# A change to a kernel

A Trainium2 kernel in raw Bass. Each change is traced through the code before it is run; then its result is given, and at the end why.

## The inputs

The reference program's inputs, by name, type and shape:

~~~text
x: float32 [3125, 128]
src: int32 [100000]
dst: int32 [100000]
edge_attr_64: float32 [100000, 64]
edge_type_16: int32 [100000]
L0_gnn_We1: float32 [320, 32]
L0_gnn_be1: float32 [32]
L0_gnn_We2: float32 [32, 128]
L0_gnn_be2: float32 [128]
L0_gnn_Wn1: float32 [256, 64]
L0_gnn_bn1: float32 [64]
L0_gnn_Wn2: float32 [64, 128]
L0_gnn_bn2: float32 [128]
L1_gnn_W: float32 [128, 128]
L1_gnn_a_src: float32 [4, 32]
L1_gnn_a_tgt: float32 [4, 32]
L2_gnn_W: float32 [128, 128]
L2_gnn_a_left: float32 [16, 8]
L2_gnn_a_right: float32 [16, 8]
L2_gnn_bias: float32 [128]
L3_gnn_bases: float32 [8, 128, 128]
L3_gnn_coefficients: float32 [16, 8]
L3_gnn_w_self: float32 [128, 128]
~~~

## The kernel

This version passes the check below. Parts that the changes do not touch are left out, as marked.

~~~python
import math
from contextlib import ExitStack
from itertools import chain
import concourse.bass as bass
from concourse import mybir
ALU = mybir.AluOpType
ACT = mybir.ActivationFunctionType
AX = mybir.AxisListType
F32 = mybir.dt.float32
I32 = mybir.dt.int32
BF16 = mybir.dt.bfloat16
SP, DVE, ACTE, PEE = mybir.EngineType.SP, mybir.EngineType.DVE, mybir.EngineType.Activation, mybir.EngineType.PE
F16 = mybir.dt.float16
P = 128
N_NODES = 3125
N_BINS = -(-N_NODES // P)
N_ROWS = N_BINS * P
FULL = N_NODES // P
LAST = N_NODES - FULL * P
D = 128
# ... lines 21 to 23 left out
TILES = 4
BLOCK = TILES * P
HALF_TILES = TILES // 2
HALF = HALF_TILES * P
UNROLL = 16
GROUP = 8
WIDE = 2 * GROUP
N_FULL = -(-N_EDGES // HALF)
N_MAIN = -(-N_EDGES // BLOCK)
N_EXTRA = N_BINS - 1
N_BLOCKS = N_MAIN + N_EXTRA // 2
N_HALVES = 2 * N_BLOCKS
# ... lines 36 to 39 left out
N_REL, N_BASES = 16, 8
HID1, HID2 = 32, 64
IN_D = EDGE_D + HID1
# ... lines 43 to 45 left out
WORDS = 1024
N_TILES = N_BLOCKS * TILES
KEY_BIT, INDEX_BIT = 18, 2
LAST_WORD = 0x7F000000
SRC_AT = 12
CHUNK = 5
LEVELS = P.bit_length() - 1
MIXED = IN_TURN = list(range(N_BLOCKS))
def real_halves(o):
    return [h for h in range(2) if o >= N_MAIN or 2 * o + h < N_FULL]
def real_tiles(o):
    return [t for t in range(TILES) if t // HALF_TILES in real_halves(o) and (o < N_MAIN or t % HALF_TILES == 0)]
def half_width(o):
    return P if o >= N_MAIN else HALF
def tile_slice(o):
    tiles = real_tiles(o)
    return slice(0, tiles[-1] + 1, HALF_TILES if o >= N_MAIN else 1)
# ... lines 63 to 85 left out
        self.eng, self.sem, self.n = eng, sem, 0
    def do(self, ins):
        self.n += 1
        ins.then_inc(self.sem, 1)
        self.eng.wait_ge(self.sem, self.n)
# ... lines 91 to 104 left out
    def sem(self, name):
        self.taken.append(self.nc.alloc_semaphore(name=f"{self.tag}_s_{name}"))
        return self.taken[-1]
# ... lines 108 to 207 left out
        ins = v.tensor_single_scalar(p_i[:, bit:bit + 1], p_i[:, 0:1], bit, ALU.logical_shift_right)
# ... lines 209 to 261 left out
def relation_weights(v, g, s_in, s_wall):
    v.wait_ge(s_in, 32)
    per_base = g.coef[:].rearrange("p (r b) -> p r b", b=N_BASES)
    wide, n = [D, 4, D], 0
    for r in range(0, N_REL, 4):
        wall = g.wall[:, r:r + 4, :]
        for b in range(N_BASES):
            ge(v, s_wall, n)
            v.tensor_tensor(g.part[:] if b else wall, g.bases[:, b, :].unsqueeze(1).broadcast_to(wide),
                            per_base[:, r:r + 4, b:b + 1].broadcast_to(wide), ALU.mult).then_inc(s_wall, 1)
            n += 1
            yield
            if b:
                v.wait_ge(s_wall, n)
                v.tensor_tensor(wall, wall, g.part[:], ALU.add).then_inc(s_wall, 1)
                n += 1
                yield
# ... lines 279 to 281 left out
        half = size // 2
# ... lines 283 to 286 left out
        here, there = there, here
# ... lines 288 to 308 left out
    here, there = g.words_in[:].bitcast(F32), g.words[:].bitcast(F32)
# ... lines 310 to 323 left out
def merged_rows(v, g, s_mrg, s_swap):
    here, there = g.words[:].bitcast(F32), g.words_in[:].bitcast(F32)
    scratch = g.H[:].rearrange("p a f -> p (a f)")
    other, turned = scratch[:, 0:WORDS], scratch[:, WORDS:2 * WORDS]
    n = swaps = 0
    for level in range(1, LEVELS + 1):
        for bit in range(level - 1, -1, -1):
            if bit == level - 1:
                own, far = g.sign[:, level:level + 1], g.less_sign[:, level:level + 1]
            else:
                own = far = g.turn_sign[:, bit:bit + 1]
            yield
            yield
            swaps += len(partners(2 ** bit))
            v.wait_ge(s_swap, 16 * swaps)
            v.tensor_scalar(turned, other, far, None, ALU.mult).then_inc(s_mrg, 1)
            n += 1
            v.wait_ge(s_mrg, n)
            v.scalar_tensor_tensor(there, here, own, turned, ALU.mult, ALU.min).then_inc(s_mrg, 1)
            n += 1
            here, there = there, here
        yield
        v.wait_ge(s_mrg, n)
        v.tensor_scalar(there, here, g.sign[:, 0:1], None, ALU.mult).then_inc(s_mrg, 1)
        n += 1
        here, there = there, here
        step = WORDS // 2
        while step:
            yield
            for _ in exchange(v, s_mrg, n, here, there, WORDS, step, False):
                pass
            n += 1
            here, there, step = there, here, step // 2
def swap_rows(sp, g, s_mrg, s_out, s_swap):
    here, there = g.words, g.words_in
# ... lines 359 to 375 left out
SORT_K = N_MAIN // 2
# ... lines 377 to 387 left out
        ins = v.scalar_tensor_tensor(sort.pick[:, a % PICKS, :], sort.rank[:], sort.base[0:SORT_P, a:a + 1],
                                     sort.in_bin[0], ALU.add, ALU.mult)
# ... lines 390 to 392 left out
    for n, half in enumerate(HALVES):
# ... lines 394 to 397 left out
        for n, half in enumerate(HALVES):
# ... lines 399 to 414 left out
def opening(nc, g, args, edges_dram, rec_d_dram):
    with Core(nc, "ord") as c:
        sort = Shared()
# ... lines 418 to 420 left out
        sort.bin_i = c.sb("bin_i", [SORT_P, SORT_J], I32)
        sort.bin_f, hot = c.sb("bin_f", [SORT_P, SORT_J], BF16), c.sb("hot", [SORT_P, SORT_J])
        sort.in_bin = [c.sb(f"in_bin{n}", [SORT_P, SORT_J], BF16)[:] for n in range(4)]
        sort.rank = c.sb("rank", [SORT_P, SORT_J], F16)
        pos_i = c.sb("pos_i", [SORT_P, SORT_J], I32)
        spare = c.sb("spare", [SORT_K, 12 * BLOCK + 1], I32)[:]
# ... lines 427 to 429 left out
        sort.pick = c.sb("pick", [SORT_P, PICKS, SORT_J])
        sort.counts = c.sb("counts", [SORT_P, N_BINS + 1])
        sort.blocks_i = c.sb("blocks_i", [P, N_BINS], I32)
        sort.upto, sort.base, sort.step = (c.sb(n, [P, N_BINS]) for n in ("upto", "base", "step"))
        sort.past, sort.cols = c.sb("past", [N_BINS, EXTRA]), c.sb("cols", [N_BINS, 1])
        sort.blocks, sort.odd, sort.start_f = g.ends, g.odd, c.sb("start_f", [P, N_EXTRA])
        bins_f = c.sb("bins_f", [P, N_HALVES])
# ... lines 437 to 439 left out
        ht, stage = c.sb("ht", [D, N_ROWS]), c.sb("stage", [P, N_BINS, HID1])
        eps = c.sb("eps", [P, 1])
        sort.p_pos, sort.p_total, sort.p_tab = (c.ps(n) for n in ("pos", "total", "tab"))
        sort.p_place = [sort.p_pos, sort.p_tab]
        p_t, p_m = [c.ps(f"t{n}") for n in range(2)], [c.ps(f"m{n}") for n in range(3)]
        sort.p_before = p_t[0]
# ... lines 446 to 451 left out
        turn, s_x = c.sems("turn", 4), c.sems("x", N_BINS // CHUNK)
# ... lines 453 to 542 left out
        def _(v):
# ... lines 544 to 567 left out
            def keep_nodes(n):
                bins = groups[n]
                here, wide = slice(bins[0], bins[-1] + 1), [P, len(bins), IN_D]
# ... lines 571 to 651 left out
        def _(gp):
# ... lines 653 to 663 left out
            with gp.If(unsorted > 0):
# ... lines 665 to 669 left out
                gp.iota(slot_no, pattern=[[1, BLOCK]], base=0, channel_multiplier=0).then_inc(s_slot, 1)
# ... lines 671 to 677 left out
def source_tables(v, ch, g, sort, turn, bins_f, s_cnt):
    v.wait_ge(s_cnt, 1)
    yield from block_tables(v, ch, g, sort, turn, g.bin_s, bins_f, g.start_s)
    yield ch.do(v.tensor_scalar(g.shift_s[:], bins_f[:], float(-P), 1.0 - P, ALU.mult, ALU.add))
THREE = [range(a, min(a + 3, N_BINS)) for a in range(0, N_BINS, 3)]
def span(bins):
    return slice(bins[0], bins[-1] + 1)
class Norm:
    def __init__(self, nc, c, g, layer):
        self.g, self.layer = g, layer
        self.stats, self.mv = c.sb("stats", [P, N_BINS, 6]), c.sb("mv", [P, N_BINS, 2])
        self.eps = c.sb("eps", [P, 1])
        self.s_own, self.s_fin, self.s_var, self.s_std, self.s_rstd, self.s_h = (
            c.sem(n) for n in "own fin var std rstd h".split())
    def begin(self, v):
        g = self.g
        self.ch = Chain(v, self.s_own)
        v.memset(self.eps[:], EPS)
        if self.layer > 1:
# ... lines 697 to 699 left out
            sums = g.acc[:, :, 0:self.heads * (self.f + 1)].rearrange("p a (h f) -> p a h f", h=self.heads)
            self.sums, total = sums, sums[:, :, :, self.f]
            self.ch.do(v.scalar_tensor_tensor(self.den, total, 0.0, total, ALU.is_equal, ALU.add))
            self.ch.do(v.reciprocal(self.den, self.den))
    def residual(self, v, n):
        g, ch, here = self.g, self.ch, span(THREE[n])
        if self.layer == 1:
            for a in THREE[n]:
                ins = v.scalar_tensor_tensor(g.X[:, a, :], g.bn2[:], g.acc[:, a, D:D + 1], g.X[:, a, :],
                                             ALU.mult, ALU.add)
# ... lines 710 to 718 stand in the diff
                                      self.den[:, a, :].unsqueeze(2).broadcast_to([P, self.heads, self.f]), ALU.mult)
            ch.do(ins)
            ch.do(v.tensor_tensor(g.X[:, here, :], g.X[:, here, :], g.TMP[:, here, :], ALU.add))
        v.sem_inc(self.s_fin, 1)
    def scan(self, v, n):
        for a in THREE[n]:
            ins = v.bn_stats(self.stats[:, a, :], self.g.X[:, a, :])
        self.ch.do(ins)
        for a in THREE[n]:
            ins = v.bn_aggr(self.mv[:, a, :], self.stats[:, a, :])
        ins.then_inc(self.s_var, 1)
    def deviation(self, act, n):
        act.wait_ge(self.s_var, n + 1)
        here = span(THREE[n])
        act.activation(self.g.std[:, here], self.mv[:, here, 1], ACT.Sqrt, bias=self.eps[:]).then_inc(self.s_std, 1)
    def scales(self, v, n):
        here = span(THREE[n])
        v.wait_ge(self.s_std, n + 1)
        self.ch.do(v.reciprocal(self.g.var[:, here], self.g.std[:, here]))
        v.scalar_tensor_tensor(self.g.mu[:, here], self.mv[:, here, 0], -1.0, self.g.var[:, here],
                               ALU.mult, ALU.mult).then_inc(self.s_rstd, 1)
    def apply(self, act, n):
        g = self.g
        act.wait_ge(self.s_rstd, n + 1)
        for a in THREE[n]:
            ins = act.activation(g.H[:, a, :], g.X[:, a, :], ACT.Relu, bias=g.mu[:, a:a + 1], scale=g.var[:, a:a + 1])
        ins.then_inc(self.s_h, 1)
    def clear(self, gp):
        for n, bins in enumerate(THREE):
            gp.wait_ge(self.s_fin, n + 1)
            gp.memset(self.g.acc[:, span(bins), :], 0.0)
def turn_three(pe, g, norm, p_t, n, s_tc, s_t):
    pe.wait_ge(norm.s_h, n + 1)
# ... lines 752 to 754 left out
    mm.then_inc(s_t, 1)
def keep_three(act, ht, p_t, n, s_t, s_tc):
    bins = THREE[n]
    act.wait_ge(s_t, n + 1)
    act.copy(ht[:, bins[0] * P:(bins[-1] + 1) * P], p_t[n % len(p_t)][:, 0:len(bins) * P]).then_inc(s_tc, 1)
def attention_nodes(nc, g, layer, tables):
    heads = 4 if layer == 1 else 8
    f, wide = D // heads, D + 2 * heads
    with Core(nc, f"n{layer}") as c:
        norm = Norm(nc, c, g, layer)
        ht, w = c.sb("ht", [D, N_ROWS]), c.sb("w", [D, wide])
        prod = c.sb("prod", [D, 2, heads, f])
        whole = c.sb("stage", [P, N_BINS, tables.shape[-1]])
        stage = whole[:, :, 0:heads * (f + 1)].rearrange("p a (h f) -> p a h f", h=heads)
        p_t, p_m, p_w = [c.ps(f"t{i}") for i in range(2)], [c.ps(f"m{i}") for i in range(2)], c.ps("w")
        s_t, s_tc, s_w, s_wc, s_m, s_mc, s_row, s_one, s_prod = (
# ... lines 771 to 773 left out
        def _(v):
# ... lines 775 to 778 left out
            rows = g.a1 if layer == 1 else g.a2
# ... lines 780 to 834 left out
        def _(sp):
            if layer == 1:
                sp.wait_ge(s_one, 1)
            rows = tables.rearrange("(a n) f -> n a f", a=N_BINS)
# ... lines 839 to 845 left out
def ge(eng, sem, value):
    if isinstance(value, int) and value <= 0:
        return
    eng.wait_ge(sem, value)
AT_ONCE = 4
def halves_of(nc, engine, table, order, most):
# ... lines 852 to 856 left out
    def two(k):
# ... lines 858 to 860 left out
        at = o % AT_ONCE * 2
# ... lines 862 to 874 left out
def gather_stage(gp, offsets, row, table, s_free, s_g, order, ready=None):
# ... lines 876 to 883 left out
def source_of(g, word=0):
# ... lines 885 to 887 left out
    own, more, at = c.sb("own", [P, N_BINS]), c.sb("more", [P, N_EXTRA]), c.sb("at", [P, N_EXTRA])
# ... lines 889 to 897 left out
def edge_mlp(nc, g, args, edge_attr, edges_dram, rec_d_dram):
    with Core(nc, "mlp") as c:
        hot = [c.sb(f"hot{b}", [P, TILES, P]) for b in range(RING)]
# ... lines 901 to 919 left out
        s_loc, s_hot_t, s_q, s_neg, s_ord, s_res, s_src = (
            c.sem(n) for n in "loc hot_t q neg ord res src".split())
# ... lines 922 to 1031 left out
        def _(pe):
# ... lines 1033 to 1041 left out
            def sides(k):
                wide = half_width(MIXED[k])
                return [(n, slice(n * HALF, n * HALF + wide), p_h2[n * HID2:(n + 1) * HID2, 0:wide]) for n in range(2)]
            def firsts(k):
                wide = half_width(MIXED[k])
# ... lines 1047 to 1082 left out
            def mm_nm(k, q, b):
# ... lines 1084 to 1086 left out
                for t in range(2):
                    for n in range(2):
                        if n * HALF_TILES + t not in real_tiles(MIXED[k]):
                            continue
                        rows = slice(n * HID2, (n + 1) * HID2)
# ... lines 1092 to 1105 left out
        def _(v):
# ... lines 1107 to 1125 left out
            def make_hot(k, q, b):
                v.wait_ge(s_loc, k + 1)
                ge(v, s_sum, k - (RING - 1))
                tick(v, s_tick)
                for t in real_tiles(MIXED[k]):
                    ins = v.tensor_scalar(hot[b % RING][:, t, :], g.iota[:],
                                          g.rec_d[:, MIXED[k] * TILES + t, 1:2].bitcast(F32), None, ALU.is_equal)
                ins.then_inc(s_hot, 1)
# ... lines 1134 to 1151 left out
RING = 4
# ... lines 1153 to 1161 left out
def bring_aims(sp, dst, starts, aim, o, s_aim):
    if o >= N_MAIN:
        for h, start in starts(o):
            sp.dma_start(aim[:, h * HALF:h * HALF + P], dst[bass.ds(start, P)].partition_broadcast(P)).then_inc(s_aim, 16)
    else:
        n = min(BLOCK, N_EDGES - o * BLOCK)
        sp.dma_start(aim[:, 0:n], dst[o * BLOCK:o * BLOCK + n].partition_broadcast(P)).then_inc(s_aim, 32)
def add_sum(nc, v, g, bin_of, p_sum, width, ring, s_sum, s_acc, s_tick):
    bins = halves_of(nc, DVE, bin_of, MIXED, N_BINS - 1)
    def fn(k, q, b):
# ... lines 1172 to 1174 left out
        v.wait_ge(s_sum, k + 1)
        for h, a in both:
            ge(v, s_acc, 2 * k + h)
            there = g.acc[:, bass.ds(a, 1), 0:width]
            v.tensor_tensor(there, there, half_sum(bank, h, width).unsqueeze(1), ALU.add).then_inc(s_acc, 3 - len(both) if h == 0 else 1)
    return fn
WORD_RUNS = [(n, min(n + 32, EXTRA)) for n in range(0, EXTRA, 32)]
DECODED_FIRST, DECODE_EVERY = 3, 12
def word_run(g, n):
# ... lines 1184 to 1192 stand in the diff
    at = {SUMMED_AT + CHUNKS * e: e for e in range(EARLY)}
    rest = iter(range(EARLY, N_BLOCKS))
# ... lines 1195 to 1217 stand in the diff
        ht = g.rec_d[:].rearrange("p a w -> p (a w)").bitcast(F32)[:, 0:N_ROWS]
        ring, banks = 3, 4
        stage = c.sb("stage", [P, ring, N_REL * D])
        sort = Shared()
        sort.blocks_i = c.sb("blocks_i", [P, N_BINS], I32)
        sort.blocks, sort.upto, sort.step = (c.sb(n, [P, N_BINS]) for n in ("blocks", "upto", "step"))
        sort.past, sort.cols = c.sb("past", [N_BINS, EXTRA]), c.sb("cols", [N_BINS, 1])
        sort.odd, sort.start_f = c.sb("odd", [P, N_EXTRA]), c.sb("start_f", [P, N_EXTRA])
        bins_f = c.sb("bins_f", [P, N_HALVES])
        hot = [c.sb(f"hot{b}", [P, TILES, P]) for b in range(HOTS)]
# ... lines 1228 to 1242 stand in the diff
        bank = [p_acc[:, n * 512:(n + 1) * 512] for n in range(len(fours))]
        p_m, p_t, sort.p_total, sort.p_pos = bank[0:banks], bank[4:5], bank[5], bank[6]
        s_v, s_t, s_tc, s_w, s_wc, s_m, s_mc, s_ma, s_cnt, s_in, s_row, s_node_i, s_early, s_tabs = (
# ... lines 1246 to 1253 stand in the diff
        def decoded(o):
# ... lines 1255 to 1275 stand in the diff
                if bins[0] < last:
                    sp.dma_start(out[bins[0] * P:last * P, :].rearrange("(a b) f -> b a f", b=P),
                                 g.X[:, bins[0]:last, :]).then_inc(s_o, 16)
            sp.dma_start(out[FULL * P:N_NODES, :], g.X[0:LAST, FULL, :]).then_inc(s_o, 16)
            sp.wait_ge(s_o, 16 * len(fours))
            sp.wait_ge(s_row, 48)
        @block.gpsimd
        def _(gp):
# ... lines 1284 to 1289 stand in the diff
                                          bass.IndirectOffsetOnAxis(node_i[:, at:at + 1], axis=0)).then_inc(s_early, 16)
            for n in range(ring):
                gp.wait_ge(s_out[n], 16 * len(range(n, N_BINS, ring)))
            for r, o in enumerate(REST):
                if r >= UNROLL:
                    gp.wait_ge(s_sum, ORDER.index(REST[r - UNROLL]) + 1)
                gp.wait_ge(s_ix, decoded(o))
                for t in real_tiles(o):
                    at = o * TILES + t
                    gp.indirect_dma_start(row[r % UNROLL][:, t, :], None, tables,
                                          bass.IndirectOffsetOnAxis(g.index[:, at:at + 1], axis=0)
# ... lines 1301 to 1310 stand in the diff
                for part in range(4):
# ... lines 1312 to 1321 stand in the diff
            starts = starts_of(nc, ACTE, g.start_s)
            for o in range(N_MAIN, N_BLOCKS):
                for h, start in starts(o):
# ... lines 1325 to 1335 stand in the diff
            pe.matmul(sort.p_total[:, 0:N_BINS], g.ones[0:SORT_P, :], g.counts[:], start=True, stop=True).then_inc(s_cnt, 1)
            turn_three(pe, g, norm, p_t, 0, s_tc, s_t)
            pe.wait_ge(s_wc, 1)
            def product(a, part):
                if a:
                    vector = by_vector(a - 1, part)
                    pe.wait_ge(s_mc if vector else s_ma, copies(vector, a - 1, part))
# ... lines 1343 to 1345 left out
            for a in range(N_BINS):
                pe.wait_ge(s_tc, a // 3 + 1)
                for part in range(4):
                    product(a, part)
                if a % 3 == 1 and a // 3 + 1 < len(THREE):
                    turn_three(pe, g, norm, p_t, a // 3 + 1, s_tc, s_t)
                if a == TURNS_AT:
                    table_turns(pe, g, sort, turn)
                if a == SUMS_AT:
                    table_sums(pe, g, sort, turn)
# ... lines 1356 to 1362 stand in the diff
            rest_bins, early_bins = (halves_of(nc, PEE, g.bin_s, ORDER, N_BINS - 1) for _ in range(2))
            def mm_sum(k):
                o = ORDER[k]
                both = (early_bins if o < EARLY else rest_bins)(k)
                pe.wait_ge(s_hot, k + 1)
                if o < EARLY:
                    pe.wait_ge(s_part, (CHUNKS - 1) * (o + 1))
                    here = early[o]
                else:
                    r = o - EARLY
                    pe.wait_ge(s_g[r % UNROLL], landed(REST, r))
# ... lines 1374 to 1379 left out
                mm.then_inc(s_sum, 1)
            def chunk(n):
                e, i = divmod(n, CHUNKS)
                if i == 0:
                    pe.wait_ge(s_early, 16 * TILES * (e + 1))
                    ge(pe, s_part, (CHUNKS - 1) * e)
                    for t in range(TILES):
                        mm = pe.transpose(p_x[:, t * P:(t + 1) * P], early[e][:, t, :], g.ident[:])
                else:
                    t, side = divmod(i - 1, 2)
                    pe.wait_ge(s_turned, e + 1)
                    ge(pe, s_part, (CHUNKS - 1) * e + i - 1)
                    mm = pe.matmul(p_x[:], turned[:, e % 2, t * P:(t + 1) * P],
                                   bases[:, 4 * side:4 * side + 4, :].rearrange("i b o -> i (b o)"), start=True, stop=True)
# ... lines 1394 to 1399 stand in the diff
        def _(v):
            ch = Chain(v, s_v)
# ... lines 1402 to 1428 stand in the diff
                        v.wait_ge(s_m, banks * a + part + 1)
                        if first and a >= ring:
# ... lines 1431 to 1441 stand in the diff
                    v.wait_ge(s_word[-1], 16 * N_EXTRA)
                    halves, tiles = slice(EXTRA, N_HALVES), slice(HALF_TILES * EXTRA, HALF_TILES * N_HALVES, HALF_TILES)
                    each = 1
                else:
                    v.wait_ge(s_word[n], 16)
                    halves, each = slice(*WORD_RUNS[n]), HALF_TILES
                    tiles = slice(HALF_TILES * halves.start, HALF_TILES * halves.stop)
                v.tensor_scalar(g.index[:, tiles], g.word[:, tiles], INDEX_BIT, 0xFFFF, ALU.logical_shift_right,
                                ALU.bitwise_and).then_inc(s_ix, 1)
                v.tensor_single_scalar(number[:, tiles], g.word[:, tiles], KEY_BIT, ALU.logical_shift_right).then_inc(s_node, 1)
                v.wait_ge(s_node, i + 1)
                wide = [P, halves.stop - halves.start, each]
# ... lines 1454 to 1475 stand in the diff
                    share, part = g.mixes[:, e * TILES + t, b:b + 1], p_x[:, j * D:(j + 1) * D]
                    if b == 0:
                        ins = v.tensor_scalar(there, part, share, None, ALU.mult)
                    else:
                        ins = v.scalar_tensor_tensor(there, part, share, there, ALU.mult, ALU.add)
                    if j < 3:
                        mixed.do(ins)
                ins.then_inc(s_part, 1)
# ... lines 1484 to 1494 stand in the diff
            for bins in fours:
                here = span(bins)
                v.tensor_tensor(g.X[:, here, :], g.X[:, here, :], p_acc[:, bins[0] * D:(bins[-1] + 1) * D].rearrange(
                    "p (a f) -> p a f", f=D), ALU.add).then_inc(s_sums, 1)
def three_parts(v, ch, parts, rest, x):
    ch.do(v.tensor_copy(parts[:, :, 0, :], x))
    ch.do(v.tensor_tensor(rest, x, parts[:, :, 0, :], ALU.subtract))
# ... lines 1502 to 1504 left out
def softmax_sum(nc, g, args):
    H, f = 4, D // 4
    W = H * (f + 1)
    ROW = W + H
    LANES = GROUP * H
    cells = [P, GROUP, TILES, H]
    with Core(nc, "gat") as c:
        rows = c.sb("row", [P, WIDE, TILES, ROW])
        aim = [c.sb(f"aim{b}", [P, BLOCK], I32) for b in range(RING)]
        hot_t = [c.sb(f"hot_t{b}", [P, BLOCK], BF16) for b in range(RING)]
        hot = [c.sb(f"hot{b}", [P, TILES, P]) for b in range(4)]
        gap = [c.sb(f"gap{b}", [P, TILES, P]) for b in range(2)]
        tgt = [c.sb(f"tgt{b}", [P, 2, 3 * H], BF16) for b in range(WIDE)]
        parts, rest = c.sb("parts", [P, N_BINS, 3, H], BF16), c.sb("rest", [P, N_BINS, H])
        s_split, s_term, s_twice, s_begun, s_least, s_old = (c.sem(n) for n in "split term twice begun least old".split())
        raw, low, score, less = (c.sb(n, [P, 2, TILES, GROUP, H]) for n in "raw low score less".split())
        local = c.sb("local", [P, 2, TILES, GROUP, H])
# ... lines 1522 to 1524 left out
        sums = c.sb("sums", [P, 2, 2 * GROUP, ROW])
        most = g.H[:].rearrange("p a f -> p (a f)")[:, 0:(N_HALVES + 1) * H].rearrange("p (n h) -> p n h", h=H)
# ... lines 1527 to 1529 left out
        p_t, p_wgt, p_fade = c.ps("t"), c.ps("wgt"), c.ps("fade")
# ... lines 1531 to 1535 left out
        s_g, s_aim, s_tick = c.sems("g", WIDE), c.sems("aim", RING), c.sem("tick")
# ... lines 1537 to 1574 left out
        def _(act):
# ... lines 1576 to 1604 left out
            def measure_gap(k, q, b):
                ge(act, s_hot, k - 1)
                tick(act, s_tick)
                for t in real_tiles(k):
                    ins = act.activation(gap[b % 2][:, t, :], g.iota[:], ACT.Square, scale=-1.0,
                                         bias=g.rec_d[:, bass.ds(k * TILES + t, 1), 1].bitcast(F32))
                ins.then_inc(s_gap, 1)
            def make_hot(k, q, b):
                act.wait_ge(s_gap, k + 1)
                ge(act, s_sum, k - 3)
                act.activation(hot[b % 4][:], gap[b % 2][:], ACT.Relu, scale=-1.0, bias=1.0).then_inc(s_hot, 1)
            def keep_sum(k, q, b):
                act.wait_ge(s_sum, k + 1)
                ge(act, s_acc, 2 * (k - (WIDE - 1)))
                at = b % GROUP * 2
                act.copy(sums[:, side(b), at:at + 2, :], p_sum[b % 2][:].rearrange("p (h w) -> p h w", h=2)[:, :, 0:ROW]).then_inc(s_kept, 1)
            def begin_extra(k, n, b, q):
                if k - (GROUP - 1) <= N_MAIN <= k:
                    act.wait_ge(s_most, known(n) + 1)
                    for at in range(0, N_EXTRA, 2 * AT_ONCE):
# ... lines 1625 to 1627 left out
                        for j, end in enumerate(ends, at):
                            ins = act.activation(begun[:, j:j + 1, :], most[:, bass.ds(end, 1), :], ACT.Relu,
                                                 scale=fresh[:, j:j + 1])
# ... lines 1631 to 1638 left out
        def _(pe):
# ... lines 1640 to 1661 left out
            def back(k, n, b, q):
                ge(pe, s_wgt, n)
                pe.wait_ge(s_top, n + 1)
                for side_at, lane_from in enumerate((lane_top, lane_mark)):
                    for t in range(TILES):
                        at = (side_at * TILES + t) * LANES
# ... lines 1668 to 1681 left out
        def _(v):
# ... lines 1683 to 1717 left out
            def tops(k, n, b, q):
                v.wait_ge(s_laned, n + 1)
                ge(v, s_back, n)
                joined, node, far = (x.rearrange("l (h e) -> l h e", h=2) for x in (same[:, 0:BLOCK], lane_loc, p_loc[0:LANES, :]))
# ... lines 1722 to 1736 left out
            def message(k, q, b):
                v.wait_ge(s_wgt, 2 * q + side(b) + 1)
                part = rows[:, b, :, 0:W].rearrange("p t (h f) -> p t h f", h=H)
# ... lines 1740 to 1746 left out
            def fades(k, n, b, q):
# ... lines 1748 to 1768 left out
                v.tensor_tensor(old, most[:, here, :], keep.unsqueeze(2).broadcast_to([P, 2 * GROUP, H]), ALU.mult).then_inc(s_old, 1)
# ... lines 1770 to 1777 left out
            def scale(k, n, b, q):
# ... lines 1779 to 1781 left out
                part = sums[:, side(b), :, 0:W].rearrange("p i (h f) -> p i h f", h=H)
                v.tensor_tensor(part, part, fade[:, side(b), 1].unsqueeze(3).broadcast_to([P, 2 * GROUP, H, f + 1]),
                                ALU.mult).then_inc(s_scaled, 1)
            bins = halves_of(nc, DVE, g.bin_d, IN_TURN, N_BINS - 1)
            def add(k, q, b):
# ... lines 1787 to 1790 left out
                for h, a in both:
# ... lines 1792 to 1794 left out
                    there = g.acc[:, bass.ds(a, 1), 0:W]
                    split = there.rearrange("p a (h f) -> p (a h) f", h=H)
                    v.tensor_tensor(kept.rearrange("p (h f) -> p h f", h=H), split,
                                    fade[:, side(b), 0, i].unsqueeze(2).broadcast_to([P, H, f + 1]),
                                    ALU.mult).then_inc(s_mul, last)
                    v.wait_ge(s_mul, n + 1)
                    v.tensor_tensor(there, kept.unsqueeze(1), sums[:, side(b), i, 0:W].unsqueeze(1), ALU.add).then_inc(s_acc, last)
# ... lines 1802 to 1807 stand in the diff
    with Core(nc, "att") as c:
        hot = [c.sb(f"hot{b}", [P, TILES, P]) for b in range(UNROLL)]
        row = [c.sb(f"row{b}", [P, TILES, heads, f + 1]) for b in range(UNROLL)]
        hot_t = [c.sb(f"hot_t{b}", [P, BLOCK]) for b in range(2)]
        tgt = [c.sb(f"tgt{b}", [P, 2, T]) for b in range(UNROLL)]
        val = [c.sb(f"val{b}", [P, TILES, heads]) for b in range(UNROLL)]
        p_hot = [c.ps(f"hot{b}") for b in range(2)]
        p_t = [c.ps(f"t{b}") for b in range(2)]
        p_sum = [c.ps(f"sum{b}") for b in range(2)]
        p_iota, p_wgt = c.ps("iota"), c.ps("wgt")
        iota, wgt = p_iota[:, 0:P], p_wgt[:, 0:TILES * heads].rearrange("p (t h) -> p t h", t=TILES)
        s_g, s_tick = c.sems("g", UNROLL), c.sem("tick")
        (s_hot, s_turn, s_turned, s_tgt, s_t, s_read, s_val, s_wgt, s_msg, s_sum, s_acc) = (
            c.sem(n) for n in "hot turn turned tgt t read val wgt msg sum acc".split())
        s_mrg, s_out, s_swap, s_iota, s_in, s_wall = (c.sem(n) for n in "mrg out swap iota in wall".split())
        g.bases, g.coef = c.sb("bases", [D, N_BASES, D]), c.sb("coef", [P, N_REL * N_BASES])
        g.part = c.sb("part", [D, 4, D])
# ... lines 1825 to 1827 left out
        def _(sp):
            sp.dma_start(g.bases[:], args["bases"].rearrange("b i o -> i b o")).then_inc(s_in, 16)
            sp.dma_start(g.coef[:], args["coefficients"].rearrange("r b -> (r b)").partition_broadcast(P)
                         ).then_inc(s_in, 16)
# ... lines 1832 to 1836 left out
        def _(act):
# ... lines 1838 to 1844 left out
            def turned(k, q, b):
                act.wait_ge(s_turn, k + 1)
                ge(act, s_t, k - 1)
                act.copy(hot_t[b % 2][:], p_hot[b % 2][:]).then_inc(s_turned, 1)
# ... lines 1849 to 1855 left out
        def _(pe):
            def turn(k, q, b):
# ... lines 1858 to 1862 left out
            def take(k, q, b):
                ge(pe, s_read, k - 1)
                pe.wait_ge(s_turned, k + 1)
# ... lines 1866 to 1869 left out
                mm.then_inc(s_t, 1)
            def mm_sum(k, q, b):
# ... lines 1872 to 1877 left out
                mm.then_inc(s_sum, 1)
            pipeline(pe, [(3, take), (1, turn), (5, mm_sum)])
        @block.vector
        def _(v):
            v.tensor_copy(iota, g.iota[:]).then_inc(s_iota, 1)
            v.wait_ge(s_iota, 1)
            def make_hot(k, q, b):
                ge(v, s_sum, k - (UNROLL - 1))
                v.tensor_tensor(hot[b][:], iota.unsqueeze(1).broadcast_to([P, TILES, P]), rec_f(g.rec_d, MIXED[k]),
                                ALU.is_equal).then_inc(s_hot, 1)
            def score(k, q, b):
                v.wait_ge(s_g[b], landed(MIXED, k))
                v.wait_ge(s_t, k + 1)
# ... lines 1891 to 1893 left out
                there = p_t[b % 2][:, 0:TILES * T].rearrange("p (t w) -> p t w", t=TILES)[:, here]
                v.tensor_tensor(x, row[b][:, here, :, f], there, ALU.add).then_inc(s_read, 1)
                v.wait_ge(s_read, k + 1)
                v.scalar_tensor_tensor(x, x, 0.2, x, ALU.mult, ALU.max).then_inc(s_val, 1)
            def message(k, q, b):
                v.wait_ge(s_wgt, k + 1)
                here = tile_slice(MIXED[k])
                v.tensor_copy(row[b][:, here, :, f], wgt[:, here])
                for t in real_tiles(MIXED[k]):
                    ins = v.tensor_tensor(row[b][:, t, :, 0:f], row[b][:, t, :, 0:f],
                                          wgt[:, t, :].unsqueeze(2).broadcast_to([P, heads, f]), ALU.mult)
# ... lines 1905 to 1911 stand in the diff
        def sb(name, shape, dt=F32):
            return ctx.enter_context(nc.sbuf_tensor(name, shape, dt))
        def dram(name, shape, dt=F32):
            return nc.dram_tensor(name, shape, dt).ap()
        g.ident, g.ones, g.earlier = sb("ident", [P, P]), sb("ones", [P, P]), sb("earlier", [P, P])
        g.iota, g.iota_blocks = sb("iota", [P, P]), sb("iota_blocks", [P, N_HALVES])
        g.rec_d = sb("rec_d", [P, HALF_TILES * N_HALVES, DW], I32)
        g.bin_d, g.bin_s = sb("bin_d", [1, N_HALVES], I32), sb("bin_s", [1, N_HALVES], I32)
        rec_d_dram = dram("rec_d_dram", [N_POS, DW], I32)
        g.words_dram = dram("words_dram", [P * WORDS], I32)
        g.words = sb("words", [P, WORDS], I32)
        g.words_in = sb("words_in", [P, WORDS], I32)
        g.word, g.index = g.words[:, 0:HALF_TILES * N_HALVES], g.words_in[:, 0:HALF_TILES * N_HALVES]
        g.sign, g.less_sign, g.turn_sign = sb("sign", [P, LEVELS + 1]), sb("less_sign", [P, LEVELS + 1]), sb("turn_sign", [P, LEVELS])
        g.start_s, g.shift_s = sb("start_s", [1, N_EXTRA], I32), sb("shift_s", [P, N_HALVES])
        g.iota_p, g.node, g.keep = sb("iota_p", [P, 1]), sb("node", [P, N_HALVES]), sb("keep", [P, N_HALVES])
# ... lines 1928 to 1933 left out
        g.X = sb("X", [P, N_BINS, D])
# ... lines 1935 to 1939 left out
        g.a1, g.a2, g.bias2 = sb("a1", [P, 2, D]), sb("a2", [P, 2, D]), sb("bias2", [P, D])
        constants(nc, g)
        g.p_i, g.counts = sb("p_i", [P, LEVELS], I32), sb("counts_s", [SORT_P, N_BINS])
        g.H, g.TMP = sb("H", [P, N_BINS, D]), sb("TMP", [P, N_BINS, D])
        g.mu, g.var, g.std = (sb(n, [P, N_BINS]) for n in ("mu", "var", "std"))
        g.acc = sb("acc", [P, N_BINS, 136])
# ... lines 1946 to 1970 left out
    arrays, args = {}, {}
# ... lines 1972 to 1974 left out
        args[short] = nc.dram_tensor(f"in_{name}", a.shape, _mybir.dt.from_np(a.dtype), kind="ExternalInput").ap()
# ... lines 1976 to 1979 left out
~~~

## The check

Each version is built for the chip and then run in the instruction-level simulator with its race detector on. The run must end, and the outputs must be finite and agree with the reference within bounds. A version can fail by a data race, a semaphore race, a deadlock, NaN or inf, wrong values, a read of memory that it has not written, or a refusal by the build. The simulator fills memory that was never written with NaN and refuses most reads of bytes that still belong to an earlier tile. The race detector takes semaphore waits and drains, with what follows from them, as order. Queue order serves between TensorE's matmuls and transposes, except in the row-tile case below; on another engine it does not order a compute instruction's write after an earlier compute instruction's read, whatever the distance. It also counts as data races, when nothing orders them, two engines on one PSUM bank and 32-partition quadrant, reads included; two matmuls from different row tiles of one tiling mode into one bank and quadrant; and two Pool instructions in which different Q7 cores both read or both write the same 16 partitions, the cores being counted from each operand's start partition. A wait on an engine's compute instruction covers its earlier compute instructions. Most reads of SBUF or PSUM bytes last written under another tensor's name are refused, padding included.

## Change 1, to the kernel above

~~~diff
--- before.py
+++ after.py
@@ -710,9 +710,6 @@
             ch.do(ins)
             ch.do(v.tensor_tensor(g.X[:, here, :], g.X[:, here, :], g.acc[:, here, 0:D], ALU.add))
         else:
-            if self.layer == 3:
-                v.tensor_tensor(g.X[:, here, :], g.X[:, here, :],
-                                g.bias2[:].unsqueeze(1).broadcast_to([P, len(THREE[n]), D]), ALU.add)
             for a in THREE[n]:
                 ins = v.tensor_tensor(g.TMP[:, a, :].rearrange("p (h f) -> p h f", h=self.heads),
                                       self.sums[:, a, :, 0:self.f],
@@ -1184,9 +1181,10 @@
     first, last = WORD_RUNS[n]
     return (g.word[:, HALF_TILES * first:HALF_TILES * last].rearrange("p (k t) -> p k t", t=HALF_TILES),
             g.words_dram[first * HALF:last * HALF].rearrange("(k p t) -> p k t", p=P, t=HALF_TILES))
-EARLY = 12
+EARLY = 16
 CHUNKS = 9
 CHUNKS_AT, TAKEN_AT, SUMMED_AT = 2, 6, 16
+FOR_NORM = 4
 TURNS_AT, SUMS_AT = 12, 15
 HOTS = 8
 def source_order():
@@ -1195,23 +1193,25 @@
     return [at[k] if k in at else next(rest) for k in range(N_BLOCKS)]
 ORDER, REST = source_order(), list(range(EARLY, N_BLOCKS))
 def by_vector(a, part):
-    return part == 3 or part == 1 and a >= len(THREE) - 2
+    return a >= FOR_NORM and part % 2 == 1
 def copies(vector, a, part):
     return sum(by_vector(*divmod(n, 4)) == vector for n in range(4 * a + part + 1))
-def early_coefs(v, ch, g, spare, kind_i, kind, coef, s_in):
-    wide = [P, EARLY * TILES, N_REL]
-    one, prod = (spare[:, n].rearrange("p (t r) -> p t r", r=N_REL) for n in range(2))
-    word = g.word[:, 0:EARLY * TILES]
-    yield ch.do(v.tensor_scalar(kind_i[:], word, INDEX_BIT, N_REL - 1, ALU.logical_shift_right, ALU.bitwise_and))
-    yield ch.do(v.tensor_copy(kind[:], kind_i[:]))
-    yield ch.do(v.tensor_single_scalar(kind[:], kind[:], 1.0, ALU.add))
-    yield ch.do(v.tensor_tensor(one, g.iota[:, 0:N_REL].unsqueeze(1).broadcast_to(wide),
-                                kind[:].unsqueeze(2).broadcast_to(wide), ALU.is_equal))
+def early_coefs(v, ch, g, one, prod, kind_i, kind, coef, s_in):
+    word, most = g.word[:, 0:EARLY * TILES], EARLY * TILES // 2
+    wide = [P, most, N_REL]
+    one, prod = (x.rearrange("p (t r) -> p t r", r=N_REL) for x in (one, prod))
+    per_base = coef[:].rearrange("p (r b) -> p b r", b=N_BASES)
+    ch.do(v.tensor_scalar(kind_i[:], word, INDEX_BIT, N_REL - 1, ALU.logical_shift_right, ALU.bitwise_and))
+    ch.do(v.tensor_copy(kind[:], kind_i[:]))
+    ch.do(v.tensor_single_scalar(kind[:], kind[:], 1.0, ALU.add))
     v.wait_ge(s_in, 32)
-    per_base = coef[:].rearrange("p (r b) -> p b r", b=N_BASES)
-    for b in range(N_BASES):
-        yield ch.do(v.tensor_tensor(prod, one, per_base[:, b].unsqueeze(1).broadcast_to(wide), ALU.mult))
-        yield ch.do(v.tensor_reduce(g.mixes[:, :, b], prod, AX.X, ALU.add))
+    for n in range(2):
+        here = slice(n * most, (n + 1) * most)
+        ch.do(v.tensor_tensor(one, g.iota[:, 0:N_REL].unsqueeze(1).broadcast_to(wide),
+                              kind[:, here].unsqueeze(2).broadcast_to(wide), ALU.is_equal))
+        for b in range(N_BASES):
+            ch.do(v.tensor_tensor(prod, one, per_base[:, b].unsqueeze(1).broadcast_to(wide), ALU.mult))
+            ch.do(v.tensor_reduce(g.mixes[:, here, b], prod, AX.X, ALU.add))
 def relation(nc, g, args, tables, out):
     with Core(nc, "rel") as c:
         norm = Norm(nc, c, g, 3)
@@ -1228,15 +1228,14 @@
         number, local = c.sb("number", [P, HALF_TILES * N_HALVES], I32), c.sb("local", [P, HALF_TILES * N_HALVES])
         rows = c.sb("row", [P, UNROLL, TILES, D])
         row = [rows[:, b] for b in range(UNROLL)]
-        spare = rows[:, 0:4].rearrange("p (n b) t f -> p n (b t f)", n=2)[:, :, 0:EARLY * TILES * N_REL]
         bases, coef = c.sb("bases", [D, N_BASES, D]), c.sb("coef", [P, N_REL * N_BASES])
         turned = c.sb("turned", [D, 2, BLOCK])
         kind_i, kind = c.sb("kind_i", [P, EARLY * TILES], I32), c.sb("kind", [P, EARLY * TILES])
         node_i = c.sb("node_i", [P, EARLY * TILES], I32)
         g.mixes = c.sb("mixes", [P, EARLY * TILES, N_BASES])
-        homes = [g.TMP[:].rearrange("p a f -> p (a f)"), g.acc[:].rearrange("p a f -> p (a f)")]
-        half = EARLY // 2
-        early = [homes[o // half][:, o % half * BLOCK:(o % half + 1) * BLOCK].rearrange("p (t f) -> p t f", t=TILES)
+        homes = [home[:].rearrange("p a f -> p (a f)") for home in (g.TMP, g.acc, g.H)]
+        each = N_ROWS // BLOCK
+        early = [homes[o // each][:, o % each * BLOCK:(o % each + 1) * BLOCK].rearrange("p (t f) -> p t f", t=TILES)
                  for o in range(EARLY)]
         fours = [range(a, min(a + 4, N_BINS)) for a in range(0, N_BINS, 4)]
         p_acc, p_x = c.ps("acc", (P, len(fours) * 4 * D)), c.ps("x")
@@ -1246,8 +1245,8 @@
             c.sem(n) for n in "v t tc w wc m mc ma cnt in row node_i early tabs".split())
         s_out, turn = c.sems("out", ring), c.sems("turn", 4)
         s_g, s_word = c.sems("g", UNROLL), c.sems("word", len(WORD_RUNS) + 1)
-        s_ix, s_hot, s_sum, s_node, s_loc, s_sums, s_o, s_chunk, s_turned, s_part, s_mix = (
-            c.sem(n) for n in "ix hot sum node loc sums o chunk turned part mix".split())
+        s_ix, s_gap, s_hot, s_sum, s_node, s_loc, s_sums, s_o, s_chunk, s_turned, s_part, s_mix = (
+            c.sem(n) for n in "ix gap hot sum node loc sums o chunk turned part mix".split())
         block = c.block()
         runs = list(range(len(WORD_RUNS)))
         order = runs[:5] + [len(runs)] + runs[5:]
@@ -1255,21 +1254,26 @@
             return order.index(len(runs) if o >= N_MAIN else 2 * o // 32) + 1
         @block.sync
         def _(sp):
-            for n in runs:
+            def words(n):
                 sp.dma_start(*word_run(g, n)).then_inc(s_word[n], 16)
-            sp.dma_start(bases[:], args["bases"].rearrange("b i o -> i b o")).then_inc(s_in, 16)
-            sp.dma_start(coef[:], args["coefficients"].rearrange("r b -> (r b)").partition_broadcast(P)).then_inc(s_in, 16)
+            words(0)
             by_node = g.tabh.rearrange("(a n) f -> n a f", a=N_BINS)
             by_bin = tables.rearrange("(a n r) f -> a n (r f)", a=N_BINS, n=P)
             for a in range(N_BINS):
-                if a in (2, 5, 7):
-                    n = (2, 5, 7).index(a)
+                if a in (1, 2, 4):
+                    n = (1, 2, 4).index(a)
                     here = slice(THREE[3 * n][0], THREE[3 * n + 2][-1] + 1)
                     sp.wait_ge(norm.s_h, 3 * n + 3)
                     sp.dma_start(by_node[:, here, :], g.H[:, here, :]).then_inc(s_row, 16)
-                sp.wait_ge(s_mc, copies(True, a, 3))
+                ge(sp, s_mc, copies(True, a, 3))
                 sp.wait_ge(s_ma, copies(False, a, 3))
                 sp.dma_start(by_bin[a], stage[:, a % ring, :]).then_inc(s_out[a % ring], 16)
+                if a in (20, 22):
+                    words((20, 22).index(a) + 1)
+            sp.dma_start(coef[:], args["coefficients"].rearrange("r b -> (r b)").partition_broadcast(P)).then_inc(s_in, 16)
+            sp.dma_start(bases[:], args["bases"].rearrange("b i o -> i b o")).then_inc(s_in, 16)
+            for n in runs[3:]:
+                words(n)
             for n, bins in enumerate(fours):
                 last = min(bins[-1] + 1, FULL)
                 sp.wait_ge(s_sums, n + 1)
@@ -1284,6 +1288,8 @@
             gp.wait_ge(s_node_i, 1)
             gp.wait_ge(s_row, 48)
             for o in range(EARLY):
+                if o == 2 * each:
+                    gp.wait_ge(s_t, len(THREE))
                 for t in range(TILES):
                     at = o * TILES + t
                     gp.indirect_dma_start(early[o][:, t, :], None, g.tabh,
@@ -1301,10 +1307,15 @@
                                           ).then_inc(s_g[r % UNROLL], 16)
         @block.scalar
         def _(act):
-            norm.deviation(act, 0)
-            norm.apply(act, 0)
-            keep_three(act, ht, p_t, 0, s_t, s_tc)
-            norm.deviation(act, 1)
+            def scaled(n):
+                if n < len(THREE):
+                    norm.deviation(act, n)
+                if 0 < n <= len(THREE):
+                    norm.apply(act, n - 1)
+            for n in range(3):
+                scaled(n)
+                if n == 1:
+                    keep_three(act, ht, p_t, 0, s_t, s_tc)
             for a in range(N_BINS):
                 if a >= ring:
                     act.wait_ge(s_out[a % ring], 16 * (a // ring))
@@ -1312,10 +1323,8 @@
                     if not by_vector(a, part):
                         act.wait_ge(s_m, banks * a + part + 1)
                         act.copy(stage[:, a % ring, part * 512:(part + 1) * 512], p_m[part]).then_inc(s_ma, 1)
-                if a + 2 < len(THREE):
-                    norm.deviation(act, a + 2)
-                if a + 1 < len(THREE):
-                    norm.apply(act, a + 1)
+                scaled(2 * a + 3)
+                scaled(2 * a + 4)
                 if a % 3 == 1 and a // 3 + 1 < len(THREE):
                     keep_three(act, ht, p_t, a // 3 + 1, s_t, s_tc)
             act.wait_ge(s_tabs, 1)
@@ -1325,11 +1334,23 @@
                     at = (2 * o + h) * HALF_TILES
                     act.dma_start(g.word[:, at:at + 1], g.words_dram[bass.ds(start, P)].rearrange("(p t) -> p t", t=1)
                                   ).then_inc(s_word[-1], 16)
-            for e in range(EARLY):
-                act.wait_ge(s_chunk, CHUNKS * e + 1)
-                if e >= 2:
-                    act.wait_ge(s_part, (CHUNKS - 1) * (e - 1))
-                act.copy(turned[:, e % 2, :], p_x[:]).then_inc(s_turned, 1)
+            def measure_gap(k):
+                o = ORDER[k]
+                ge(act, s_sum, k - (HOTS - 1))
+                act.wait_ge(s_loc, decoded(o))
+                for t in real_tiles(o):
+                    at = o * TILES + t
+                    ins = act.activation(hot[k % HOTS][:, t, :], g.iota[:], ACT.Square, scale=-1.0, bias=local[:, at:at + 1])
+                ins.then_inc(s_gap, 1)
+            def make_hot(k):
+                act.wait_ge(s_gap, k + 1)
+                there = hot[k % HOTS][:, tile_slice(ORDER[k]), :]
+                act.activation(there, there, ACT.Relu, scale=-1.0, bias=1.0).then_inc(s_hot, 1)
+            for k in range(N_BLOCKS + 1):
+                if k < N_BLOCKS:
+                    measure_gap(k)
+                if k:
+                    make_hot(k - 1)
         @block.tensor
         def _(pe):
             pe.transpose(p_m[3][:, 0:D], g.w_self[:], g.ident[:]).then_inc(s_w, 1)
@@ -1356,7 +1377,6 @@
             pe.wait_ge(s_mc, copies(True, N_BINS - 1, 3))
             pe.wait_ge(s_ma, copies(False, N_BINS - 1, 3))
             pe.wait_ge(s_tabs, 1)
-            pe.wait_ge(s_in, 32)
             for a in range(N_BINS):
                 pe.matmul(p_acc[:, a * D:(a + 1) * D], ht[:, a * P:(a + 1) * P], g.w_self[:],
                           start=(a % 4 == 0), stop=True, skip_group_check=True)
@@ -1394,6 +1414,9 @@
                 mm.then_inc(s_chunk, 1)
             for k in range(N_BLOCKS):
                 mm_sum(k)
+                if k == CHUNKS_AT:
+                    pe.wait_ge(s_in, 32)
+                    pe.wait_ge(s_mix, 1)
                 if 0 <= k - CHUNKS_AT < CHUNKS * EARLY:
                     chunk(k - CHUNKS_AT)
         @block.vector
@@ -1402,27 +1425,17 @@
             v.wait_ge(s_w, 1)
             v.tensor_copy(g.w_self[:], p_m[3][:, 0:D]).then_inc(s_wc, 1)
             norm.begin(v)
-            norm.residual(v, 0)
-            norm.scan(v, 0)
-            norm.residual(v, 1)
-            norm.scales(v, 0)
-            norm.scan(v, 1)
+            for n in range(len(THREE)):
+                norm.residual(v, n)
+                if n:
+                    norm.scales(v, n - 1)
+                norm.scan(v, n)
+            norm.scales(v, len(THREE) - 1)
             v.wait_ge(s_word[0], 16)
             v.tensor_scalar(node_i[:], g.word[:, 0:EARLY * TILES], INDEX_BIT + 4, 0xFFF, ALU.logical_shift_right,
                             ALU.bitwise_and).then_inc(s_node_i, 1)
-            def tables_s():
-                yield from source_tables(v, ch, g, sort, turn, bins_f, s_cnt)
-                v.sem_inc(s_tabs, 1)
-                yield from early_coefs(v, ch, g, spare, kind_i, kind, coef, s_in)
-            later = tables_s()
+            later = source_tables(v, ch, g, sort, turn, bins_f, s_cnt)
             for a in range(N_BINS):
-                n = a + 2
-                if n < len(THREE):
-                    norm.residual(v, n)
-                if n <= len(THREE):
-                    norm.scales(v, n - 1)
-                if n < len(THREE):
-                    norm.scan(v, n)
                 first = True
                 for part in range(4):
                     if by_vector(a, part):
@@ -1431,11 +1444,11 @@
                             v.wait_ge(s_out[a % ring], 16 * (a // ring))
                         first = False
                         v.tensor_copy(stage[:, a % ring, part * 512:(part + 1) * 512], p_m[part]).then_inc(s_mc, 1)
-                        if n > len(THREE):
+                        if a >= len(THREE) - 1:
                             next(later, None)
             for _ in later:
                 pass
-            v.sem_inc(s_mix, 1)
+            v.sem_inc(s_tabs, 1)
             def decode(i):
                 n = order[i]
                 if n == len(runs):
@@ -1454,22 +1467,15 @@
                 v.tensor_tensor(local[:, tiles].rearrange("p (h t) -> p h t", t=each),
                                 number[:, tiles].rearrange("p (h t) -> p h t", t=each),
                                 g.shift_s[:, halves].unsqueeze(2).broadcast_to(wide), ALU.add).then_inc(s_loc, 1)
-            def make_hot(k):
-                o = ORDER[k]
-                ge(v, s_sum, k - (HOTS - 1))
-                v.wait_ge(s_loc, decoded(o))
-                here, wide = tile_slice(o), [P, len(real_tiles(o)), P]
-                v.tensor_tensor(hot[k % HOTS][:, here, :], g.iota[:].unsqueeze(1).broadcast_to(wide),
-                                local[:, o * TILES:(o + 1) * TILES][:, here].unsqueeze(2).broadcast_to(wide),
-                                ALU.is_equal).then_inc(s_hot, 1)
             mixed = Chain(v, s_mix)
             mixed.n = 1
             def mix(n):
                 e, i = divmod(n, CHUNKS)
+                v.wait_ge(s_chunk, n + 1)
                 if i == 0:
+                    v.tensor_copy(turned[:, e % 2, :], p_x[:]).then_inc(s_turned, 1)
                     return
                 t, side = divmod(i - 1, 2)
-                v.wait_ge(s_chunk, n + 1)
                 there = early[e][:, t, :]
                 for j in range(4):
                     b = 4 * side + j
@@ -1484,11 +1490,12 @@
                 v.wait_ge(s_part, (CHUNKS - 1) * e + i)
             for i in range(DECODED_FIRST):
                 decode(i)
+            early_coefs(v, ch, g, p_x[:], turned[:, 0, :], kind_i, kind, coef, s_in)
+            v.sem_inc(s_mix, 1)
             for k in range(N_BLOCKS):
                 i = DECODED_FIRST + k // DECODE_EVERY
                 if k % DECODE_EVERY == 0 and i < len(order):
                     decode(i)
-                make_hot(k)
                 if 0 <= k - TAKEN_AT < CHUNKS * EARLY:
                     mix(k - TAKEN_AT)
             v.wait_ge(s_sum, N_BLOCKS)
@@ -1802,6 +1809,10 @@
             pipeline(v, [(0, make_hot_t), (3, at_end(add_terms)), (4, at_end(elu)), (6, at_end(tops)),
                          (8, at_end(subtract)), (16, message), (19, at_end(fades)),
                          (20, at_end(scale)), (28, add)])
+def add_bias(v, g):
+    for bins in THREE:
+        here = g.X[:, span(bins), :]
+        yield v.tensor_tensor(here, here, g.bias2[:].unsqueeze(1).broadcast_to([P, len(bins), D]), ALU.add)
 def attention_sum(nc, g, args):
     heads, f = 8, D // 8
     W, T = heads * (f + 1), heads
@@ -1905,7 +1916,7 @@
                 ins.then_inc(s_msg, 1)
             unrolled([(0, make_hot), (3, score), (4, message),
                       (6, add_sum(nc, v, g, g.bin_d, p_sum, W, 2, s_sum, s_acc, s_tick))],
-                     chain(merged_rows(v, g, s_mrg, s_swap), relation_weights(v, g, s_in, s_wall)), UNROLL)
+                     chain(add_bias(v, g), merged_rows(v, g, s_mrg, s_swap), relation_weights(v, g, s_in, s_wall)), UNROLL)
 def graph_layers(nc, args, out):
     g = Shared()
     with ExitStack() as ctx:
~~~

### Trace

1. The diff in order.
- `residual`: the layer 3 add of `g.bias2` into `g.X` goes.
- Constants: `EARLY` 12→16, `FOR_NORM = 4`, and `by_vector` becomes parts 1 and 3 from a=4.
- `early_coefs`: `one` and `prod` become `p_x` and `turned[:, 0]`, in two halves of 32 tiles.
- Homes: `g.H` is the third, `each = 6`; new `s_gap`.
- sync: words 0 first, words 1 and 2 at a=20 and 22, the rest after the loop with `coef` and `bases`; `by_node` at a=1, 2, 4.
- gpsimd: waits `s_t` before o=12.
- scalar: `scaled(n)`, and one-hots through Square and Relu.
- tensor: the `s_in` wait moves to k=2, with an `s_mix` wait.
- vector: all norms first, tables in `later`, the `turned` copy in `mix`, `early_coefs` after three decodes.
- `add_bias` joins the generator in `attention_sum`.

2. Does bias reach X once? `add_bias` runs over the nine groups of THREE, covering bins 0 to 24 with no overlap. The residual of layer 3 then adds TMP to X. The order of the two adds is the same as before. The groups do not touch each other, and `merged_rows` works in words and H, not X. The write of `g.bias2`, the body of `unrolled` and the barrier between cores are in lines left out. No printed attention_sum line reads X.

3. Do nine more generator steps overrun? `merged_rows` yields 28·2 + 7·11 = 133, `relation_weights` 4·15 = 60, and now 9 more: 202. How `unrolled` drains a remainder is not printed.

4. Norm start, traced for deadlock. Act: `scaled(0)` = deviation 0; `scaled(1)` = deviation 1, apply 0, then `keep_three` 0, which waits s_t 1; PE's `turn_three` 0 needs s_h 1, already given. `scaled(2)` = deviation 2, apply 1. Vector n=1: residual 1, scales 0 (s_std 1), scan 1. So deviation 1 gets s_var 2. In general deviation n needs scan n, which follows scales n-1, which needs deviation n-1. In a=0 act copies four parts and then runs `scaled(3)` and `scaled(4)`. Vector owes no copy for a<4, so PE's four products depend only on act. a=3 runs `scaled(9)`, apply 8, so s_h=9. No cycle here.

5. sync: at a=1 it waits s_h 3, given by `scaled(3)` in act's a=0. At a=2 it waits 6, given by `scaled(6)` in a=1. At a=4 it waits 9, given in act's a=3, which itself needs only s_out[0]=16 from store 0. `ge(sp, s_mc, 0)` skips for a<4. At a=4, `copies(True,4,3)=2` and `copies(False,4,3)=18`, summing to 20. Closed.

6. PE: for a=5 part 1, vector is true for (4,1), so it waits s_mc 1, the copy of p_m[1]. `turn_three` 1 at a=1 needs s_h 2; `turn_three` 8 at a=22 needs 9. `keep_three` on act matches them. Stage slots: act and vector each wait s_out[a%3] ≥ 16·(a//3). Closed.

7. Tables: could PE at TURNS_AT=12 wait for a vector step that has become later? Before, steps began when a+2>9, so a=8, two copies per bin. Now they begin at a ≥ 8, parts 1 and 3, also two. `s_tabs` comes after the generator is exhausted, and every `ch.do` has waited. PE's reuse of the banks in p_acc waits s_tabs, s_mc and s_ma. Closed.

8. g.H as a home: `each` = 3200//512 = 6; o=12..15 use columns 0..2047 of 3200. H's readers are the three `by_node` stores (s_row 48) and the nine transposes (`gp.wait_ge(s_t, 9)`). H's writer, apply, precedes both. TMP and acc are last read in residual 8, before s_h 9. Closed for all three homes.

9. Run 0 holds 32 halves = 64 tiles = EARLY·TILES, so of the word runs `node_i` and `early_coefs` need only s_word[0], which vector waits on. `mixes`, `kind`, `kind_i` and `node_i` grow 704 bytes per partition together, and the spare view costs nothing; the SBUF total cannot be formed.

10. `early_coefs`: p_x is one 2 KiB bank, 512 fp32 = 32·16. Its write is 4-byte from VectorE, and the multiply reads one PSUM input beside SBUF `coef`, which the Trainium skill's PSUM page allows (at most one tensor input). Does PE touch p_x meanwhile? Its first chunk follows `pe.wait_ge(s_mix, 1)` at k=2, and `v.sem_inc(s_mix, 1)` follows waited `ch.do`s. p_acc takes seven banks, p_x the eighth. Later s_mix increments need s_chunk, hence PE past its wait, so the wait has only one possible first increment. s_in 32 is fed by both loads before the wait ends.

11. `mix`, i=0: wait s_chunk 9e+1, then copy p_x to turned[e%2]. For e=2, PE's reads of turned[0] in chunks 1..8 are earlier than chunk 18, so covered. PE's chunk i=1 waits s_turned e+1 before overwriting p_x. Chunk 0 of e+1 waits s_part 8(e+1), after the last read. Closed.

12. Schedule: early sums sit at k=16+9e, the last at 151; chunk 143 is issued at k=145 and mixed at 149. The last sum needs s_part 128, given by then. N_EDGES is left out, though P·WORDS suggests a length over 151 blocks. Vector at k waits PE at k-4. First rest block o=16 needs decode 2, done before the loop; run 5 (o=80) is decoded at k=36, needed near k=70. No cycle.

13. One-hots on act: (local − iota)² is 0 or ≥1, and Relu(1−x) gives 1 or 0, as is_equal did. Slot k%8 is reused after s_sum k-7, which is sum k-8 finished. The in-place Relu waits s_gap k+1, and PE waits s_hot k+1. For an extra block, tiles 0 and 2 are written and `tile_slice` is 0:3:2, the same tiles. `local` for those comes from the extra decode, behind s_loc. Act reaches measure_gap(k) having made hot k-2, enough for sum k-8. Closed.

14. No fault was found. The riskiest new access is the gather into g.H, closed by `gp.wait_ge(s_t, len(THREE))` with s_row 48; next is p_x as scratch, closed by the s_mix wait. What remains is the unseen loading of `bias2`, the `unrolled` helper and the space total. The forecast is a pass.

Verdict before the run: it passes the check (chance of passing: 83 in 100).

### Result

The version passed the check. It also gave the right result on a Trainium2 chip.

## Why change 1 passed

A near version deadlocked:

~~~text
DeadlockException: Deadlock detected!
simulate(): machine quiescent with 13 timeline(s) still parked — deadlock:
  Core 0: DVE waits for PE, PE waits for DVE.
  The program has branches, so an instruction said to be still to come may never run.
  Core 0: DVE is stuck at I-95690 (TensorCopy, kernel.py:179): rel_s_turn1 (Sem124) is 0 and must be >= 1. PE I-90239 (Matmult, kernel.py:192) would add 1, but comes 20 instructions after I-90205, where PE is stuck.
[cut]
~~~

From that version to this one:

~~~diff
--- before.py
+++ after.py
@@ -1445,5 +1445,6 @@
                         first = False
                         v.tensor_copy(stage[:, a % ring, part * 512:(part + 1) * 512], p_m[part]).then_inc(s_mc, 1)
-                        next(later, None)
+                        if a >= len(THREE) - 1:
+                            next(later, None)
             for _ in later:
                 pass
~~~

The place most easily broken is the pacing of `later = source_tables(...)` against PE. DVE advances the generator once after each of its stage copies from a=8 on, and some of its steps wait for PE's `table_turns`, issued only at `if a == TURNS_AT:` with `TURNS_AT` 12. Before that point PE's products wait for DVE's copies through `pe.wait_ge(s_mc if vector else s_ma, ...)`.

`by_vector` now gives DVE parts 1 and 3 from a=4. The near version called `next(later, None)` after each of these copies, so up to 15 steps could run before copy (11, 3), the last that PE's bin 12 needs. Its run stopped with DVE at a TensorCopy waiting for `rel_s_turn1` to reach 1, the PE Matmult that raises it 20 instructions beyond PE's stop. PE's own wait is likely on `s_mc`; the message does not name it.

`if a >= len(THREE) - 1:` starts the steps at a=8. Only 7 can then precede that copy, the same pace as before the change, where `n > len(THREE)` also meant a=8 with two copies per bin. The rule comes from the code: a step that waits for `turn` must not stand before a copy PE needs to reach `table_turns`. The message shows the cycle when it does.

The trace in hindsight. The forecast was right. Step 7 decided it: the same start at a=8 and two copies per bin as before. It leaned on left-out bodies of `block_tables` and `table_turns`, so the step holding the `turn` wait was not counted, only the equal pace.

Step 4: "PE's four products depend only on act" is false; `pe.wait_ge(s_wc, 1)` waits for DVE first. Step 5: "itself needs only s_out[0]=16" is false; act's a=3 also waits for `s_m` 13 to 16 and, in `scaled(9)`, `s_rstd` 9. Neither opens a cycle.

Steps 2, 3, 9 and 12 left `bias2`, `unrolled`, the space total and N_EDGES open; the pass settles these for this version. Step 12's "over 151 blocks" was a guess.

To carry over. When a change gives an engine more copies and each copy also advances a generator, count how many generator steps now run before the last copy the other engine needs to reach the instructions those steps wait for.
